# Image block of routed convolutions, attention, feed-forward layers and Fourier mixing

A Trainium2 kernel in raw Bass, and a series of changes to it. Each change is traced through the code, then its result is given.

Each pass over `q` takes four images, turns them into a channel-major tensor `T`, and adds to it two routed convolutions, an attention step, an fp8 feed-forward layer, a Fourier layer and a second feed-forward layer. The tensor engine runs every matmul and transpose into the eight PSUM banks of `P`; the scalar and vector engines empty the banks, the gpsimd engine zeroes or fills padding, and the sync engine loads and stores. The stages reuse the bytes of `arena`, `SQ`, `D` and `acc`. Each engine runs its own loop, over `NQ` passes or, on the sync engine, `NQ - 1` with the last store behind it, and order between engines comes from semaphores whose thresholds are `q * self.per + n`, where `per` is the number of increments in one pass.

## The inputs

The reference program's inputs, by name, type and shape:

~~~text
x: float32 [32, 56, 56, 24]
L0_conv_Wr: float32 [24, 4]
L0_conv_br: float32 [4]
L0_conv_Wpw: float32 [4, 24, 96]
L0_conv_bpw: float32 [4, 96]
L0_conv_Wdw: float32 [4, 3, 3, 96]
L0_conv_bdw: float32 [4, 96]
L0_conv_Wpwl: float32 [4, 96, 24]
L0_conv_bpwl: float32 [4, 24]
L0_conv_g1: float32 [96]
L0_conv_b1: float32 [96]
L0_conv_m1: float32 [96]
L0_conv_v1: float32 [96]
L0_conv_g2: float32 [96]
L0_conv_b2: float32 [96]
L0_conv_m2: float32 [96]
L0_conv_v2: float32 [96]
L0_conv_g3: float32 [24]
L0_conv_b3: float32 [24]
L0_conv_m3: float32 [24]
L0_conv_v3: float32 [24]
L1_conv_Wr: float32 [24, 4]
L1_conv_br: float32 [4]
L1_conv_Wpw: float32 [4, 24, 96]
L1_conv_bpw: float32 [4, 96]
L1_conv_Wdw: float32 [4, 3, 3, 96]
L1_conv_bdw: float32 [4, 96]
L1_conv_Wpwl: float32 [4, 96, 24]
L1_conv_bpwl: float32 [4, 24]
L1_conv_g1: float32 [96]
L1_conv_b1: float32 [96]
L1_conv_m1: float32 [96]
L1_conv_v1: float32 [96]
L1_conv_g2: float32 [96]
L1_conv_b2: float32 [96]
L1_conv_m2: float32 [96]
L1_conv_v2: float32 [96]
L1_conv_g3: float32 [24]
L1_conv_b3: float32 [24]
L1_conv_m3: float32 [24]
L1_conv_v3: float32 [24]
L2_attn_Wqkv: float32 [24, 72]
L2_attn_bqkv: float32 [72]
L2_attn_Wff: float32 [24, 24]
L2_attn_bff: float32 [24]
L2_ffn_W1: float32 [96, 24]
L2_ffn_b1: float32 [96]
L2_ffn_W2: float32 [24, 96]
L2_ffn_b2: float32 [24]
L3_attn_w1: float32 [48, 24]
L3_attn_bn1_gamma: float32 [48]
L3_attn_bn1_beta: float32 [48]
L3_attn_bn1_mean: float32 [48]
L3_attn_bn1_var: float32 [48]
L3_attn_r: float32 [48, 48]
L3_attn_i: float32 [48, 48]
L3_attn_rb: float32 [48]
L3_attn_ib: float32 [48]
L3_attn_w2: float32 [24, 48]
L3_attn_bn2_gamma: float32 [24]
L3_attn_bn2_beta: float32 [24]
L3_attn_bn2_mean: float32 [24]
L3_attn_bn2_var: float32 [24]
L3_ffn_W1: float32 [96, 24]
L3_ffn_b1: float32 [96]
L3_ffn_W2: float32 [24, 96]
L3_ffn_b2: float32 [24]
~~~

## The kernel

This version passes the check below. Parts that the changes do not touch are left out, as marked.

~~~python
from contextlib import ExitStack
import concourse.bass as bass
from concourse import mybir
import numpy as np
F32 = mybir.dt.float32
F16 = mybir.dt.float16
F8 = mybir.dt.float8e5
ALU = mybir.AluOpType
ACT = mybir.ActivationFunctionType
AX = mybir.AxisListType
HW = 56
TOK = HW * HW
CH = 24
QI = 4
R = QI * CH
HID = 96
NT = QI * HID // 128
E = 4
CK = 448
NCK = TOK // CK
BLK = 112
NB = TOK // BLK
BPG = CK // BLK
SR = 14
NS = HW // SR
PITCH = 64
PADW = HW + 2
LB = 14
LN_N = TOK // LB
FH = 48
K1 = HW // 2 + 1
HDIM = 4
PE_TAPS = (0, 1, 2)
VE_TAPS = tuple(t for t in range(9) if t not in PE_TAPS)
NTAP = 9
DCOL = NTAP + 2 + CH
PACKS = {
# ... lines 38 to 51 left out
def size(shape):
    return int(np.prod(shape))
class Signal:
    def __init__(self, sem, per_quad):
        self.sem, self.per = sem, per_quad
    def at(self, q, n):
        return q * self.per + n
def build(nc, x, packs, out):
    NQ = x.shape[0] // QI
    x_v = x.rearrange("b h w c -> b (h w c)").rearrange("b (p f) -> b p f", p=BLK)
    out_v = out.rearrange("b h w c -> b (h w c)").rearrange("b (p f) -> b p f", p=BLK)
    BF = NB * CH
    with ExitStack() as ctx:
        def sb(name, shape, dt=F32):
            return ctx.enter_context(nc.sbuf_tensor(name, list(shape), dt))
        def sig(name, per_quad):
            return Signal(ctx.enter_context(nc.semaphore(name)), per_quad)
# ... lines 69 to 94 left out
        T = sb("T", [R, TOK])
        D = sb("D", [128, TOK])
        SQ = sb("SQ", [R, TOK])
        Y = sb("Y", [R + 1, 64 * HW])
        arena = sb("arena", [128, NT * PADW * PADW + 2 * NT * SR * HW])
        acc = sb("acc", [128, 2, SR * HW])
        part = sb("part", [R, 8])
# ... lines 102 to 116 left out
        cA = sb("cA", [R, 1])
        H1 = arena[:, 0:NT * PADW * PADW].rearrange("p (j r w) -> p j r w", j=NT, r=PADW)
        h2 = arena[:, NT * PADW * PADW:].rearrange("p (b j n) -> p b j n", b=2, j=NT)
        f16a = arena[:, 0:2 * NT * CK // 2].bitcast(F16).rearrange("p (b n) -> p b n", b=2)
        o = NT * CK
# ... lines 122 to 130 left out
        YT = arena[0:BLK, reg1:reg1 + NB * (R + 1)].rearrange("p (b n) -> p b n", b=NB)
# ... lines 132 to 135 left out
        UV = arena[0:R, 0:58 * 112].rearrange("p (s n) -> p s n", s=58)
        WT = arena[0:2 * K1, 0:HW * R].rearrange("p (x n) -> p x n", x=HW)
        Y2 = arena[:, reg1:reg1 + reg2].rearrange("p (k j c) -> p k j c", k=K1, j=2)
        Wf = arena[0:R, reg1:reg1 + HW * 2 * K1].rearrange("p (x k) -> p x k", x=HW)
        pp = arena[0:R, o2:o2 + 2 * 896].rearrange("p (b k n) -> p b k n", b=2, k=2)
        m13 = SQ[:, 0:2 * 896].rearrange("p (b k n) -> p b k n", b=2, k=2)
        m24 = accf[0:R, 0:896].rearrange("p (k n) -> p k n", k=2)
        m24 = [m24, SQ[:, 1792:1792 + 896].rearrange("p (k n) -> p k n", k=2)]
        S2 = D[0:2 * HW, 0:K1 * R].rearrange("p (k n) -> p k n", k=K1)
        P = ctx.enter_context(nc.psum_tensor("P", [128, 8, 512], F32))
        def rows2(p0, p1, bank):
            return P[p0:p1, bank:bank + 2, :].rearrange("p b (r w) -> p (b r) w", w=PITCH)[:, 0:SR, 0:HW]
        par_loaded = {k: sig(f"par_{k}_loaded", 0) for k in PACKS}
        xin_loaded = sig("xin_loaded", 16 * QI)
        out_stored = sig("out_stored", 16)
        consts_set = sig("consts_set", 0)
        setup_act = sig("setup_act", 0)
        setup_vec = sig("setup_vec", 0)
        pads_zero = sig("pads_zero", 1)
        fpads_zero = sig("fpads_zero", 1)
        in_tp = sig("in_transposed", NCK)
        in_evac = sig("in_evacuated", NCK)
        chain_v = sig("vector_chain", 0)
        pw_ready = sig("pooled_weights_ready", 2)
        lg_psum = sig("logits_in_psum", 2)
        lg_ready = sig("logits_ready", 2)
        rw_ready = sig("routing_ready", 2)
        cw_ready = sig("conv_weights_ready", 2)
        NU = NS * NT
        h1_psum = sig("h1_in_psum", 2 * NU)
        h1_ready = sig("h1_ready", 2 * NU)
        dw_psum = sig("dw_in_psum", 2 * NU)
        dw_taken = sig("dw_taken", 2 * NU)
        acc_ready = sig("acc_ready", 2 * NU)
        h2_ready = sig("h2_ready", 2 * NU)
        cv_psum = sig("conv_out_in_psum", 2 * NS)
        cv_added = sig("conv_out_added", 2 * NS)
        cen_psum = sig("centred_in_psum", 4 * NCK)
        d_ready = sig("centred_ready", 4 * NCK)
        sq_ready = sig("squares_ready", 4 * NCK)
        var_psum = sig("variance_in_psum", 4)
        sd_ready = sig("deviation_ready", 4)
        rs_ready = sig("rstd_ready", 4)
        rs_psum = sig("rstd_in_psum", 4 * NCK)
        y_ready = sig("normalised_ready", 4 * NCK)
        yt_psum = sig("yt_in_psum", NCK)
        yt_ready = sig("yt_ready", NCK)
        gram_psum = sig("gram_in_psum", 1)
        att_v = sig("attention_vector_step", 5)
        att_p = sig("attention_tensor_step", 4)
        at_psum = sig("attention_in_psum", NCK)
        at_added = sig("attention_added", NCK)
        f1_psum = sig("ffn_hidden_in_psum", 2 * NCK)
        f1_half = sig("ffn_hidden_half", 2 * NCK)
        f1_bias = sig("ffn_hidden_biased", 2 * NCK)
        f1_ready = sig("ffn_hidden_ready", 2 * NCK)
        f2_psum = sig("ffn_out_in_psum", 2 * NCK)
        f2_half = sig("ffn_out_half", 2 * NCK)
        f2_bias = sig("ffn_out_biased", 2 * NCK)
        f2_added = sig("ffn_added", 2 * NCK)
        NX, NA, NSG, NW, NBI, NTR, NFO = 14, 12, 8, 6, 8, 12, 7
        hf_psum = sig("fourier_hidden_in_psum", NX)
        hf_ready = sig("fourier_hidden_ready", NX)
        ya_psum = sig("first_dft_in_psum", NA)
        ya_act = sig("first_dft_by_act", NA // 2)
        ya_vec = sig("first_dft_by_vec", NA // 2)
        sp_psum = sig("spectrum_in_psum", NSG)
        sp_act = sig("spectrum_scaled", NSG)
        sp_sum = sig("spectrum_mixed", NSG)
        sp_relu = sig("spectrum_rectified", NSG)
        uv_ready = sig("folded_spectrum_ready", NSG)
        s2_psum = sig("projected_in_psum", NW)
        s2_ready = sig("projected_ready", NW)
        wf_psum = sig("second_idft_in_psum", NBI)
        wf_act = sig("second_idft_by_act", NBI // 2)
        wf_vec = sig("second_idft_by_vec", NBI // 2)
        wt_psum = sig("turned_in_psum", NTR)
        wt_act = sig("turned_by_act", NTR // 2)
        wt_vec = sig("turned_by_vec", NTR // 2)
        fo_psum = sig("fourier_out_in_psum", NFO)
        fo_added = sig("fourier_added", NFO)
        ot_psum = sig("out_in_psum", NCK)
        ot_act = sig("out_by_act", 4)
        ot_vec = sig("out_by_vec", 3)
        waits_passed = sig("waits_passed", 0)
        def stand(eng):
            eng.sem_inc(waits_passed.sem)
        def hold(eng, signal, value):
            eng.wait_ge(signal.sem, value)
            stand(eng)
        tok_j = T[:, :].rearrange("c (p j) -> c j p", j=NB)
        T_xy = T[:, :].rearrange("c (y x) -> c x y", x=HW)
        Y_x = Y[:, :].rearrange("c (y x) -> c x y", x=HW)
        block = ctx.enter_context(nc.Block())
        @block.sync
        def _(sp):
            def load(q):
                for i in range(QI):
                    sp.dma_start(xin[:, :, CH * i:CH * (i + 1)],
                                 x_v[bass.ds(q * QI + i, 1), :, :].rearrange("b p (j c) -> (b p) j c", c=CH)
                                 ).then_inc(xin_loaded.sem, 16)
            sp.dma_start(pack_t["a"][:, :], packs["a"]).then_inc(par_loaded["a"].sem, 16)
            load(0)
            sp.dma_start(pack_t["b"][:, :], packs["b"]).then_inc(par_loaded["b"].sem, 16)
            def store(q):
                sp.wait_ge(ot_act.sem, ot_act.at(q, 4))
                sp.wait_ge(ot_vec.sem, ot_vec.at(q, 3))
                sp.dma_start(out_v[bass.ds(q * QI, QI), :, :].rearrange("b p f -> p b f"), xout[:, :, :]).then_inc(out_stored.sem, 16)
            if NQ > 1:
                with sp.Fori(0, NQ - 1) as q:
                    sp.wait_ge(in_tp.sem, in_tp.at(q, NCK))
                    load(q + 1)
                    store(q)
            store(NQ - 1)
            sp.wait_ge(out_stored.sem, 16 * (NQ + 1))
        @block.gpsimd
        def _(pool_e):
            pool_e.sem_inc(out_stored.sem, 16)
            for n, (dst, value) in enumerate(((Y[0:R, TOK:], 0.0), (Y[R:R + 1, :], 1.0), (eps[:, 0:1], 1e-5), (eps[:, 1:2], 1e-3))):
                pool_e.memset(dst, value).then_inc(consts_set.sem, 1)
                pool_e.wait_ge(consts_set.sem, n + 1)
            with pool_e.Fori(0, NQ) as q:
                hold(pool_e, in_evac, in_evac.at(q, NCK))
                for j in range(NT):
                    pool_e.memset(H1[:, j, 0:PADW:PADW - 1, :], 0.0)
                    last = pool_e.memset(H1[:, j, 1:1 + HW, 0:PADW:PADW - 1], 0.0)
                last.then_inc(pads_zero.sem, 1)
                hold(pool_e, cv_added, cv_added.at(q, 2 * NS))
                pool_e.memset(YT[:, :, R:R + 1], 1.0).then_inc(pads_zero.sem, 1)
                hold(pool_e, f2_added, f2_added.at(q, NCK))
                pool_e.memset(Hf[:, :, HW:64], 0.0).then_inc(fpads_zero.sem, 1)
        pads_zero.per = 2
        @block.tensor
        def _(pe):
            def input_transposes(q):
                pe.wait_ge(xin_loaded.sem, xin_loaded.at(q, 16 * QI))
                for g in range(NCK):
                    if g >= 4:
                        pe.wait_ge(in_evac.sem, in_evac.at(q, g - 3))
                    for s in range(BPG):
                        j = BPG * g + s
                        last = pe.transpose(P[0:R, g % 4, BLK * s:BLK * (s + 1)],
                                            xin[:, j, :], par["ident"][0:BLK, 0:BLK])
                    last.then_inc(in_tp.sem, 1)
            def router(q, L):
                pe.wait_ge(pw_ready.sem, pw_ready.at(q, L + 1))
                for n in range(1 + NT):
                    last = pe.matmul(P[:, 6, E * n:E * (n + 1)], par["sel"][0:R, 128 * n:128 * (n + 1)],
                                     pw[:, :], start=True, stop=True)
                last.then_inc(lg_psum.sem, 1)
            def conv(q, L):
# ... lines 287 to 297 left out
                def dw(s, j):
                    u = NT * s + j
                    need = NT * min(s + 1, NS - 1) + j + 1
                    pe.wait_ge(h1_ready.sem, h1_ready.at(q, U0 + need))
                    if u >= 1:
                        pe.wait_ge(dw_taken.sem, dw_taken.at(q, U0 + u))
                    for h, (r0, n) in enumerate(((0, 8), (8, 6))):
                        for k, tap in enumerate(PE_TAPS):
                            r, c = SR * s + r0 + tap // 3, tap % 3
                            last = pe.matmul(P[:, 4 + h, 0:n * PITCH].rearrange("p (r w) -> p r w", w=PITCH)[:, :, 0:HW],
                                             diag[:, j, k, :], H1[:, j, r:r + n, c:c + HW],
                                             start=(k == 0), stop=(k == len(PE_TAPS) - 1))
                    last.then_inc(dw_psum.sem, 1)
                def pw2(s):
                    pe.wait_ge(h2_ready.sem, h2_ready.at(q, U0 + NT * (s + 1)))
                    if s >= 1:
                        pe.wait_ge(cv_added.sem, cv_added.at(q, L * NS + s))
                    for j in range(NT):
                        for h, (r0, n) in enumerate(((0, 8), (8, 6))):
# ... lines 317 to 321 left out
                for j in range(NT):
                    pw1(0, j)
                for s in range(NS):
                    for j in range(NT):
                        if s + 1 < NS:
                            pw1(s + 1, j)
                        dw(s, j)
                        if j == 1 and s >= 1:
                            pw2(s - 1)
                pw2(NS - 1)
            def layer_norm(q, n):
                N0 = n * NCK
                for c in range(NCK):
                    if c >= 4:
                        pe.wait_ge(d_ready.sem, d_ready.at(q, N0 + c - 3))
                    pe.matmul(P[0:R, c % 4, 0:CK], par["cen"][0:R, :], T[:, CK * c:CK * (c + 1)],
                              start=True, stop=True).then_inc(cen_psum.sem, 1)
                for b in range(LB):
                    if b % 2 == 0:
                        pe.wait_ge(sq_ready.sem, sq_ready.at(q, N0 + b // 2 + 1))
                    last = pe.matmul(P[0:LB * QI, 4, 0:LN_N], par["selv"][0:R, b, :],
                                     SQ[:, LN_N * b:LN_N * (b + 1)], start=(b == 0), stop=(b == LB - 1))
                last.then_inc(var_psum.sem, 1)
                pe.wait_ge(rs_ready.sem, rs_ready.at(q, n + 1))
                for c in range(NCK):
                    if c >= 4:
                        pe.wait_ge(y_ready.sem, y_ready.at(q, N0 + c - 3))
                    for h in range(2):
                        last = pe.matmul(P[0:R, c % 4, LN_N * h:LN_N * (h + 1)],
                                         par["selb"][0:LB * QI, 2 * c + h, :], rstd[:, :], start=True, stop=True)
                    last.then_inc(rs_psum.sem, 1)
            def attention(q):
# ... lines 354 to 360 left out
                for g in range(NCK):
                    pe.wait_ge(y_ready.sem, y_ready.at(q, g + 1))
                    if g >= 2:
                        pe.wait_ge(yt_ready.sem, yt_ready.at(q, g - 1))
# ... lines 365 to 374 left out
                pe.matmul(P[0:R, 7, 32:32 + CH], par["s97"][0:R + 1, :], att[:, 0, 0:CH],
                          start=True, stop=True).then_inc(att_p.sem, 1)
                pe.wait_ge(att_v.sem, att_v.at(q, 2))
                pe.matmul(P[0:R, 7, 64:64 + CH], par["wkbd"][0:R, :], att[0:R, 1, 0:CH],
                          start=True, stop=True).then_inc(att_p.sem, 1)
                pe.wait_ge(att_v.sem, att_v.at(q, 3))
                pe.matmul(P[0:R, 7, 96:96 + CH + 1], bd[:, 0, :], par["wqt"][0:R, :],
                          start=True, stop=True).then_inc(att_p.sem, 1)
                pe.wait_ge(att_v.sem, att_v.at(q, 4))
                pe.matmul(P[0:R, 7, 128:128 + CH], bd[:, 1, :], par["wff"][0:R, :], start=True, stop=True)
                pe.matmul(P[0:R, 7, 160:161], par["wffbd"][0:R, :], att[0:R, 4, CH:CH + 1],
                          start=True, stop=True).then_inc(att_p.sem, 1)
                pe.wait_ge(att_v.sem, att_v.at(q, 5))
                for c in range(NCK):
                    if c >= 4:
                        pe.wait_ge(at_added.sem, at_added.at(q, c - 3))
                    pe.matmul(P[0:R, c % 4, 0:CK], bd[:, 2, :], Y[0:R, CK * c:CK * (c + 1)],
                              start=True, stop=True).then_inc(at_psum.sem, 1)
            def ffn(q, L):
                C0 = L * NCK
                def second(c):
                    pe.wait_ge(f1_ready.sem, f1_ready.at(q, C0 + c + 1))
                    if c >= 2:
                        pe.wait_ge(f2_half.sem, f2_half.at(q, C0 + c - 1))
                    stand(pe)
                    for j in range(NT):
                        last = pe.matmul(P[0:R, 6 + c % 2, 0:CK], w2q[L][:, j, :],
                                         h8[:, c % 2, CK * j:CK * (j + 1)], start=(j == 0), stop=(j == NT - 1))
                    last.then_inc(f2_psum.sem, 1)
                pe.wait_ge(y_ready.sem, y_ready.at(q, (2 + 2 * L) * NCK))
                for c in range(NCK):
                    if c >= 2:
                        pe.wait_ge(f1_half.sem, f1_half.at(q, C0 + c - 1))
                    stand(pe)
                    for j in range(NT):
                        last = pe.matmul(P[:, 3 * (c % 2) + j, 0:CK], w1q[L][:, 128 * j:128 * (j + 1)],
                                         y8[:, CK * c:CK * (c + 1)], start=True, stop=True)
                    last.then_inc(f1_psum.sem, 1)
                    if c >= 1:
                        second(c - 1)
                second(NCK - 1)
            def fourier(q):
                pe.wait_ge(y_ready.sem, y_ready.at(q, 3 * NCK))
                for g in range(NX):
                    if g >= 4:
                        pe.wait_ge(hf_ready.sem, hf_ready.at(q, g - 3))
                    for s in range(4):
                        for j in range(2):
                            last = pe.matmul(P[64 * j:64 * (j + 1), g % 4, R * s:R * (s + 1)],
                                             Y_x[:, 4 * g + s, :], par["fw1"][0:R + 1, R * j:R * (j + 1)],
                                             start=True, stop=True)
# ... lines 426 to 448 left out
                for g in range(NW):
                    k_end = min(5 * g + 5, K1)
                    pe.wait_ge(uv_ready.sem, uv_ready.at(q, (2 * k_end - 1) // 8 + 1))
                    if g >= 4:
                        pe.wait_ge(s2_ready.sem, s2_ready.at(q, g - 3))
# ... lines 454 to 461 left out
                    pe.wait_ge(s2_ready.sem, s2_ready.at(q, (k_end - 1) // 5 + 1))
                    if g >= 4:
                        pe.wait_ge(wf_act.sem, wf_act.at(q, (g - 4) // 2 + 1))
                        if g >= 5:
                            pe.wait_ge(wf_vec.sem, wf_vec.at(q, (g - 5) // 2 + 1))
                    for k in range(4 * g, k_end):
                        o = 2 * HW * (k % 4)
                        last = pe.matmul(P[0:R, g % 4, o:o + 2 * HW], S2[:, k, :], par["g"][0:2 * HW, k, :],
                                         start=True, stop=True)
                    last.then_inc(wf_psum.sem, 1)
                pe.wait_ge(wf_act.sem, wf_act.at(q, NBI // 2))
                pe.wait_ge(wf_vec.sem, wf_vec.at(q, NBI // 2))
                for g in range(NTR):
                    if g >= 4:
                        pe.wait_ge(wt_act.sem, wt_act.at(q, (g - 4) // 2 + 1))
                        if g >= 5:
                            pe.wait_ge(wt_vec.sem, wt_vec.at(q, (g - 5) // 2 + 1))
                    stand(pe)
                    for xx in range(5 * g, min(5 * g + 5, HW)):
                        o = R * (xx % 5)
                        last = pe.transpose(P[0:2 * K1, 4 + g % 4, o:o + R], Wf[:, xx, :], par["ident"][0:R, 0:R])
                    last.then_inc(wt_psum.sem, 1)
                pe.wait_ge(wt_act.sem, wt_act.at(q, NTR // 2))
                pe.wait_ge(wt_vec.sem, wt_vec.at(q, NTR // 2))
                for g in range(NFO):
                    if g >= 4:
                        pe.wait_ge(fo_added.sem, fo_added.at(q, g - 3))
                    for s in range(8):
                        last = pe.matmul(P[0:R, g % 4, HW * s:HW * (s + 1)], WT[:, 8 * g + s, :],
                                         par["ir"][0:2 * K1, :], start=True, stop=True)
                    last.then_inc(fo_psum.sem, 1)
            def output_transposes(q):
                for g in range(NCK):
                    if g >= 4:
                        pe.wait_ge(ot_act.sem, ot_act.at(q, (g - 4) // 2 + 1))
# ... lines 497 to 503 left out
                pe.wait_ge(ot_vec.sem, ot_vec.at(q, 3))
            pe.wait_ge(par_loaded["a"].sem, 16)
            pe.wait_ge(par_loaded["b"].sem, 16)
            pe.wait_ge(consts_set.sem, 4)
            pe.wait_ge(setup_vec.sem, 1)
            with pe.Fori(0, NQ) as q:
                input_transposes(q)
                for L in range(2):
                    router(q, L)
                    conv(q, L)
                pe.wait_ge(cv_added.sem, cv_added.at(q, 2 * NS))
                layer_norm(q, 0)
                attention(q)
                pe.wait_ge(at_added.sem, at_added.at(q, NCK))
                layer_norm(q, 1)
                ffn(q, 0)
                pe.wait_ge(f2_added.sem, f2_added.at(q, NCK))
                layer_norm(q, 2)
                fourier(q)
                pe.wait_ge(fo_added.sem, fo_added.at(q, NFO))
                layer_norm(q, 3)
                ffn(q, 1)
                pe.wait_ge(f2_added.sem, f2_added.at(q, 2 * NCK))
                output_transposes(q)
        @block.scalar
        def _(act):
            def setup():
                act.wait_ge(par_loaded["a"].sem, 16)
                act.wait_ge(par_loaded["b"].sem, 16)
                act.wait_ge(consts_set.sem, 4)
                for L in range(2):
# ... lines 535 to 545 left out
            def copy_in(q):
                for g in range(NCK):
                    act.wait_ge(in_tp.sem, in_tp.at(q, g + 1))
                    act.activation(tok_j[:, BPG * g:BPG * (g + 1), :], P[0:R, g % 4, 0:CK].rearrange("p (s n) -> p s n", s=BPG),
                                   ACT.Copy, accum_out=part[:, g:g + 1]).then_inc(in_evac.sem, 1)
            def conv(q, L):
                U0 = L * NU
# ... lines 553 to 557 left out
                def relu1(s, j):
                    u = NT * s + j
                    act.wait_ge(h1_psum.sem, h1_psum.at(q, U0 + u + 1))
                    act.activation(H1[:, j, 1 + SR * s:1 + SR * (s + 1), 1:1 + HW], rows2(0, 128, 2 * (u % 2)),
                                   ACT.Relu, bias=biasA[:, j, 1:2], scale=bns[L][:, j, 1:2]).then_inc(h1_ready.sem, 1)
                def relu2(u):
                    s, j = u // NT, u % NT
                    act.wait_ge(acc_ready.sem, acc_ready.at(q, U0 + u + 1))
                    if s >= 2:
                        act.wait_ge(cv_psum.sem, cv_psum.at(q, L * NS + s - 1))
                    act.activation(h2[:, s % 2, j, :], acc[:, u % 2, :], ACT.Relu, bias=biasA[:, j, 0:1],
                                   scale=bns[L][:, j, 0:1]).then_inc(h2_ready.sem, 1)
                for j in range(NT):
                    relu1(0, j)
                for s in range(NS):
                    for j in range(NT):
                        if s + 1 < NS:
                            relu1(s + 1, j)
                        u = NT * s + j
# ... lines 577 to 579 left out
            def layer_norm(q, n):
                for c in range(NCK):
                    act.wait_ge(d_ready.sem, d_ready.at(q, n * NCK + c + 1))
                    act.activation(SQ[:, CK * c:CK * (c + 1)], D[0:R, CK * c:CK * (c + 1)], ACT.Square).then_inc(sq_ready.sem, 1)
                act.wait_ge(var_psum.sem, var_psum.at(q, n + 1))
                act.activation(sdev[:, :], P[0:LB * QI, 4, 0:LN_N], ACT.Sqrt, bias=eps[0:LB * QI, 0:1]).then_inc(sd_ready.sem, 1)
            def attention(q):
                act.wait_ge(pads_zero.sem, pads_zero.at(q, 2))
                for g in range(NCK):
                    act.wait_ge(yt_psum.sem, yt_psum.at(q, g + 1))
                    act.activation(YT[:, BPG * g:BPG * (g + 1), 0:R], P[0:BLK, 4 + g % 2, 0:BPG * R].rearrange("p (s n) -> p s n", s=BPG),
                                   ACT.Copy).then_inc(yt_ready.sem, 1)
            def ffn(q, L):
                C0 = L * NCK
                def out_half(c):
                    act.wait_ge(f2_psum.sem, f2_psum.at(q, C0 + c + 1))
                    if c >= 2:
                        act.wait_ge(f2_bias.sem, f2_bias.at(q, C0 + c - 1))
                    act.activation(o16[:, 0, c % 2, :], P[0:R, 6 + c % 2, 0:CK], ACT.Copy).then_inc(f2_half.sem, 1)
                for c in range(NCK):
                    act.wait_ge(f1_psum.sem, f1_psum.at(q, C0 + c + 1))
                    if c >= 2:
                        act.wait_ge(f1_bias.sem, f1_bias.at(q, C0 + c - 1))
                    act.activation(f16a[:, c % 2, :].rearrange("p (j n) -> p j n", j=NT),
                                   P[:, 3 * (c % 2):3 * (c % 2) + NT, 0:CK], ACT.Copy).then_inc(f1_half.sem, 1)
                    if c >= 1:
                        out_half(c - 1)
                out_half(NCK - 1)
# ... lines 608 to 671 left out
        def _(ve):
# ... lines 673 to 677 left out
            def setup():
                ve.wait_ge(par_loaded["a"].sem, 16)
                ve.wait_ge(par_loaded["b"].sem, 16)
                for L in range(2):
                    ve.tensor_copy(w1q[L][:, :], par[f"w1{L}"][0:R, :], saturate=False)
# ... lines 683 to 723 left out
            def router(q, L):
                if L == 0:
                    ve.wait_ge(in_evac.sem, in_evac.at(q, NCK))
                link(ve.tensor_reduce(pool[:, :], part[:, 0:(NCK if L == 0 else NS)], AX.X, ALU.add), q)
                ve.tensor_scalar(pw[:, :], par[f"wr{L}"][0:R, :], pool[:, :], 1.0 / TOK, ALU.mult, ALU.mult).then_inc(pw_ready.sem, 1)
                ve.wait_ge(lg_psum.sem, lg_psum.at(q, L + 1))
                ve.tensor_tensor(rw[:, :], P[:, 6, 0:16], par[f"br{L}"][:, :], ALU.add).then_inc(lg_ready.sem, 1)
                ve.wait_ge(rw_ready.sem, rw_ready.at(q, L + 1))
                ve.tensor_tensor(mixd[:, :, :, :], par[f"wd{L}"][:, :, :, :],
                                 rw[:, E:16].rearrange("p (j e) -> p j e", j=NT).unsqueeze(2).broadcast_to([128, NT, DCOL, E]), ALU.mult)
                link(ve.tensor_tensor(mixk[:, :, :], par[f"wkx{L}"][0:R, :, :],
                                      rw[0:R, 0:E].unsqueeze(1).broadcast_to([R, HID + 1, E]), ALU.mult), q)
                ve.tensor_reduce(Dm[:, :, :].rearrange("p j t -> p (j t)"), mixd[:, :, :, :].rearrange("p j t e -> p (j t) e"), AX.X, ALU.add)
                link(ve.tensor_reduce(Wks[:, :], mixk[:, :, :], AX.X, ALU.add), q)
                ve.tensor_tensor(Wk1[:, :].rearrange("p (i m) -> p i m", i=QI), Wks[:, 0:HID].unsqueeze(1).broadcast_to([R, QI, HID]),
                                 par["maskI"][0:R, :].unsqueeze(2).broadcast_to([R, QI, HID]), ALU.mult)
                ve.tensor_tensor(Wk2[:, :, :].rearrange("p j (i f) -> p j i f", i=QI),
                                 Dm[:, :, NTAP + 2:].unsqueeze(2).broadcast_to([128, NT, QI, CH]),
                                 ms3[L][:, :, :].rearrange("p j (i f) -> p j i f", i=QI), ALU.mult)
                for j in range(NT):
                    for k, tap in enumerate(PE_TAPS):
                        ve.tensor_scalar(diag[:, j, k, :], par["ident"][:, :], Dm[:, j, tap:tap + 1], None, ALU.mult)
                ve.tensor_scalar(bias3[:, :], Wks[:, HID:HID + 1], bn3s[L][:, 0:1], bn3s[L][:, 1:2], ALU.mult, ALU.add)
                link(ve.tensor_tensor(biasA[:, :, :], Dm[:, :, NTAP:NTAP + 2], bns[L][:, :, :], ALU.mult), q)
                ve.tensor_tensor(biasA[:, :, :], biasA[:, :, :], bnc[L][:, :, :], ALU.add).then_inc(cw_ready.sem, 1)
            def conv(q, L):
                U0 = L * NU
                def taps(s, j):
                    u = NT * s + j
                    a = acc[:, u % 2, :].rearrange("p (r w) -> p r w", w=HW)
                    ve.wait_ge(dw_psum.sem, dw_psum.at(q, U0 + u + 1))
                    ve.wait_ge(h1_ready.sem, h1_ready.at(q, U0 + NT * min(s + 1, NS - 1) + j + 1))
                    if u >= 2:
                        ve.wait_ge(h2_ready.sem, h2_ready.at(q, U0 + u - 1))
                    for k, tap in enumerate(VE_TAPS):
                        r, c = SR * s + tap // 3, tap % 3
                        ins = ve.scalar_tensor_tensor(a, H1[:, j, r:r + SR, c:c + HW], Dm[:, j, tap:tap + 1],
                                                      rows2(0, 128, 4) if k == 0 else a, ALU.mult, ALU.add)
                        if k == 0:
# ... lines 763 to 768 left out
                def add(s):
                    t = T[:, SR * s * HW:SR * (s + 1) * HW].rearrange("p (r w) -> p r w", w=HW)
                    ve.wait_ge(cv_psum.sem, cv_psum.at(q, L * NS + s + 1))
                    ve.scalar_tensor_tensor(t, rows2(0, R, 6), bias3[:, :], t, ALU.add, ALU.add,
                                            accum_out=part[:, s:s + 1]).then_inc(cv_added.sem, 1)
                for s in range(NS):
                    for j in range(NT):
                        taps(s, j)
                    if s >= 1:
                        add(s - 1)
                add(NS - 1)
                ve.wait_ge(cv_added.sem, cv_added.at(q, (L + 1) * NS))
            def layer_norm(q, n, fp8):
                N0 = n * NCK
                for c in range(NCK):
                    ve.wait_ge(cen_psum.sem, cen_psum.at(q, N0 + c + 1))
                    ve.tensor_copy(D[0:R, CK * c:CK * (c + 1)], P[0:R, c % 4, 0:CK]).then_inc(d_ready.sem, 1)
                ve.wait_ge(sd_ready.sem, sd_ready.at(q, n + 1))
                ve.reciprocal(rstd[:, :], sdev[:, :]).then_inc(rs_ready.sem, 1)
                for c in range(NCK):
                    ve.wait_ge(rs_psum.sem, rs_psum.at(q, N0 + c + 1))
                    if fp8:
                        stand(ve)
                    dst = y8 if fp8 else Y
                    ve.tensor_tensor(dst[0:R, CK * c:CK * (c + 1)], D[0:R, CK * c:CK * (c + 1)], P[0:R, c % 4, 0:CK],
                                     ALU.mult, saturate=False).then_inc(y_ready.sem, 1)
            def attention(q):
                def to_blocks(n, src):
                    return ve.tensor_tensor(bd[:, n, :].rearrange("p (i c) -> p i c", i=QI), src.unsqueeze(1).broadcast_to([R, QI, CH]),
                                            par["maskI"][0:R, :].unsqueeze(2).broadcast_to([R, QI, CH]), ALU.mult)
                ve.wait_ge(gram_psum.sem, gram_psum.at(q, 1))
                link(ve.tensor_tensor(Gm[:, :], P[0:R + 1, 6, 0:R + 1], par["m97"][0:R + 1, :], ALU.mult), q)
                ve.tensor_scalar(att[:, 0, 0:CH], par["wva"][0:R + 1, :], Gm[:, R:R + 1], None, ALU.mult).then_inc(att_v.sem, 1)
                ve.wait_ge(att_p.sem, att_p.at(q, 1))
                ve.tensor_copy(att[0:R, 2, 0:CH], P[0:R, 7, 32:32 + CH])
                ve.tensor_copy(att[0:R, 1, 0:CH], P[0:R, 7, 0:CH]).then_inc(att_v.sem, 1)
                ve.wait_ge(att_p.sem, att_p.at(q, 2))
                ve.wait_ge(att_v.sem, att_v.at(q, 2))
                link(ve.scalar_tensor_tensor(att[0:R, 3, 0:CH], att[0:R, 2, 0:CH], par["bk"][0:R, :], P[0:R, 7, 64:64 + CH], ALU.mult, ALU.add), q)
                link(ve.tensor_tensor(att[0:R, 3, 0:CH], att[0:R, 3, 0:CH], par["hmask"][0:R, :], ALU.mult), q)
                to_blocks(0, att[0:R, 3, 0:CH]).then_inc(att_v.sem, 1)
                ve.wait_ge(att_p.sem, att_p.at(q, 3))
                link(ve.tensor_copy(att[0:R, 4, 0:CH + 1], P[0:R, 7, 96:96 + CH + 1]), q)
                to_blocks(1, att[0:R, 4, 0:CH]).then_inc(att_v.sem, 1)
                ve.wait_ge(att_p.sem, att_p.at(q, 4))
                ve.tensor_tensor(cA[:, :], P[0:R, 7, 160:161], par["bff"][0:R, :], ALU.add)
                to_blocks(2, P[0:R, 7, 128:128 + CH]).then_inc(att_v.sem, 1)
                ve.wait_ge(att_v.sem, att_v.at(q, 5))
                for c in range(NCK):
                    t = T[:, CK * c:CK * (c + 1)]
                    ve.wait_ge(at_psum.sem, at_psum.at(q, c + 1))
                    ve.scalar_tensor_tensor(t, P[0:R, c % 4, 0:CK], cA[:, :], t, ALU.add, ALU.add).then_inc(at_added.sem, 1)
            def ffn(q, L):
                C0 = L * NCK
                def out_add(c):
                    ve.wait_ge(f2_half.sem, f2_half.at(q, C0 + c + 1))
                    ve.tensor_scalar(o16[:, 1, c % 2, :], o16[:, 0, c % 2, :], qb[L][0:R, NT:NT + 1], None, ALU.add).then_inc(f2_bias.sem, 1)
                    ve.wait_ge(f2_bias.sem, f2_bias.at(q, C0 + c + 1))
                    t = T[:, CK * c:CK * (c + 1)]
                    ve.tensor_tensor(t, t, o16[:, 1, c % 2, :], ALU.add).then_inc(f2_added.sem, 1)
                for c in range(NCK):
                    ve.wait_ge(f1_half.sem, f1_half.at(q, C0 + c + 1))
                    for j in range(NT):
                        last = ve.tensor_scalar(f16b[:, c % 2, CK * j:CK * (j + 1)], f16a[:, c % 2, CK * j:CK * (j + 1)],
                                                qb[L][:, j:j + 1], 0.0, ALU.add, ALU.max)
                    last.then_inc(f1_bias.sem, 1)
                    ve.wait_ge(f1_bias.sem, f1_bias.at(q, C0 + c + 1))
                    if c >= 2:
                        ve.wait_ge(f2_psum.sem, f2_psum.at(q, C0 + c - 1))
                    stand(ve)
                    ve.tensor_copy(h8[:, c % 2, :], f16b[:, c % 2, :], saturate=False).then_inc(f1_ready.sem, 1)
                    if c >= 1:
                        out_add(c - 1)
                out_add(NCK - 1)
            def fourier(q):
                for g in range(1, NA, 2):
                    ve.wait_ge(ya_psum.sem, ya_psum.at(q, g + 1))
                    ve.tensor_copy(Y2[:, :, :, 8 * g:8 * g + 8].rearrange("p k j c -> p c j k"),
                                   P[:, 4 + g % 4, 0:16 * K1].rearrange("p (c j k) -> p c j k", c=8, j=2)).then_inc(ya_vec.sem, 1)
                def fold(g):
                    n = min(8, 2 * K1 - 8 * g)
                    ve.wait_ge(sp_relu.sem, sp_relu.at(q, g + 1))
                    ins = []
                    for k, op in ((0, ALU.add), (1, ALU.subtract)):
                        ins.append(ve.scalar_tensor_tensor(UV[:, 8 * g:8 * g + n, HW * k:HW * (k + 1)],
                                                           m24[g % 2][:, k, 0:n * HW].rearrange("p (s w) -> p s w", w=HW), 0.0,
                                                           m13[:, g % 2, k, 0:n * HW].rearrange("p (s w) -> p s w", w=HW), ALU.max, op))
                    ins[-1].then_inc(uv_ready.sem, 1)
                for g in range(NSG):
                    n = min(8, 2 * K1 - 8 * g)
                    ve.wait_ge(sp_act.sem, sp_act.at(q, g + 1))
                    if g >= 2:
                        ve.wait_ge(uv_ready.sem, uv_ready.at(q, g - 1))
                    xi = P[0:R, 2 * (g % 2):2 * (g % 2) + 2, :].rearrange("p b (s w) -> p (b s) w", w=128)[:, 0:n, HW:2 * HW]
                    rd, idg = par["fri"][0:R, 0:1], par["fri"][0:R, 1:2]
                    for dst, k, sc in ((m13[:, g % 2, 0], 0, fneg[:, 1:2]), (m24[g % 2][:, 0], 0, idg),
                                       (m13[:, g % 2, 1], 1, rd), (m24[g % 2][:, 1], 1, fneg[:, 0:1])):
                        last = ve.scalar_tensor_tensor(dst[:, 0:n * HW].rearrange("p (s w) -> p s w", w=HW), xi, sc,
                                                       pp[:, g % 2, k, 0:n * HW].rearrange("p (s w) -> p s w", w=HW), ALU.mult, ALU.add)
                    last.then_inc(sp_sum.sem, 1)
                    if g >= 1:
                        fold(g - 1)
                fold(NSG - 1)
                for g in range(1, NBI, 2):
                    n = min(4, K1 - 4 * g)
                    ve.wait_ge(wf_psum.sem, wf_psum.at(q, g + 1))
                    ve.tensor_copy(Wf.rearrange("p x (k r) -> p k r x", r=2)[:, 4 * g:4 * g + n, :, :],
                                   P[0:R, g % 4, 0:n * 2 * HW].rearrange("p (k r x) -> p k r x", k=n, r=2)).then_inc(wf_vec.sem, 1)
                for g in range(1, NTR, 2):
                    n = min(5, HW - 5 * g)
# ... lines 879 to 881 left out
                    t = T_xy[:, 8 * g:8 * g + 8, :]
                    ve.wait_ge(fo_psum.sem, fo_psum.at(q, g + 1))
                    ve.scalar_tensor_tensor(t, P[0:R, g % 4, 0:8 * HW].rearrange("p (s n) -> p s n", s=8), fbias[:, 1:2], t,
                                            ALU.add, ALU.add).then_inc(fo_added.sem, 1)
            def copy_out(q):
                ve.wait_ge(out_stored.sem, out_stored.at(q, 16))
                for g in range(1, NCK, 2):
                    ve.wait_ge(ot_psum.sem, ot_psum.at(q, g + 1))
                    ve.tensor_copy(xout[:, :, :].rearrange("p i (j c) -> p j i c", c=CH)[:, BPG * g:BPG * (g + 1), :, :],
                                   P[0:BLK, g % 4, 0:BPG * R].rearrange("p (s i c) -> p s i c", s=BPG, i=QI)).then_inc(ot_vec.sem, 1)
            setup()
            LINKS = 2 * (4 + NU * (len(VE_TAPS) - 2)) + 4
            before = links[0]
            with ve.Fori(0, NQ) as q:
                for L in range(2):
                    router(q, L)
                    conv(q, L)
                layer_norm(q, 0, False)
                attention(q)
                layer_norm(q, 1, True)
                ffn(q, 0)
                layer_norm(q, 2, False)
                fourier(q)
                layer_norm(q, 3, True)
                ffn(q, 1)
                copy_out(q)
            assert links[0] - before == LINKS, (links[0] - before, LINKS)
def _shape_constants():
    row_i, row_c = np.arange(R) // CH, np.arange(R) % CH
    hid_i = np.arange(NT * 128) // HID
    same = (row_i[:, None] == row_i[None, :]).astype(np.float32)
    c = {"ident": np.eye(128), "maskI": (row_i[:, None] == np.arange(QI)[None, :])}
    c["sel"] = np.concatenate([same, np.zeros((R, 128 - R)), row_i[:, None] == hid_i[None, :]], axis=1)
    m2 = hid_i[:, None] == row_i[None, :]
    c["mask2"] = m2.reshape(NT, 128, R).transpose(1, 0, 2)
    c["cen"] = np.eye(R) - same / CH
    selv = np.zeros((R, LB, LB * QI))
# ... lines 919 to 949 left out
def _parameters(a):
# ... lines 951 to 953 left out
    def tiles(v):
        return v.reshape(NT, 128, *v.shape[1:]).swapaxes(0, 1)
# ... lines 956 to 960 left out
    for L in range(2):
# ... lines 962 to 964 left out
        p[f"br{L}"] = np.tile(g["br"], (128, 4))
# ... lines 966 to 973 left out
        p[f"bn3f{L}"] = np.tile(np.stack([g["g3"], g["v3"]])[None], (128, 1, 1))
# ... lines 975 to 992 left out
    p["fbn1"] = np.tile(np.stack([np.tile(m["bn1_" + k], QI) for k in ("gamma", "beta", "mean", "var")])[None], (R + 1, 1, 1))
    p["fri"] = np.tile(np.stack([np.diagonal(m["r"]), np.diagonal(m["i"]), m["rb"], m["ib"]], axis=1), (2, 1))
    p["fw2"] = blocks(m["w2"].T, 2)
    p["fbn2f"] = np.tile(np.stack([np.tile(m["bn2_gamma"], 2), np.tile(m["bn2_var"], 2)])[None], (R, 1, 1))
# ... lines 997 to 1005 left out
def kernel(**inputs):
# ... lines 1007 to 1014 left out
    for key, items in PACKS.items():
        arrays[f"in_pack_{key}"] = _pack(items, vals)
        packs[key] = nc.dram_tensor(f"in_pack_{key}", arrays[f"in_pack_{key}"].shape, F32, kind="ExternalInput").ap()
    x_ap = nc.dram_tensor("in_x", x.shape, F32, kind="ExternalInput").ap()
    out_ap = nc.dram_tensor("out_y", x.shape, F32, kind="ExternalOutput").ap()
# ... lines 1020 to 1023 left out
~~~

## The check

Each version is built for the chip and then run in the instruction-level simulator with its race detector on. The run must end, and the outputs must be finite and agree with the reference within bounds. A version can fail by a data race (a PSUM bank conflict among them), a semaphore race, a deadlock, NaN or inf, wrong values, a read of memory that it has not written, or a refusal by the build. The simulator fills memory that was never written with NaN and refuses most reads of bytes that still belong to an earlier tile.

## Change 1, to the kernel above

~~~diff
--- before.py
+++ after.py
@@ -182,7 +182,7 @@
         yt_ready = sig("yt_ready", NCK)
         gram_psum = sig("gram_in_psum", 1)
         att_v = sig("attention_vector_step", 5)
-        att_p = sig("attention_tensor_step", 4)
+        att_p = sig("attention_tensor_step", 5)
         at_psum = sig("attention_in_psum", NCK)
         at_added = sig("attention_added", NCK)
         f1_psum = sig("ffn_hidden_in_psum", 2 * NCK)
~~~

The change raises the per-pass count of the `att_p` signal from 4 to 5, which alters the threshold that `att_p.at(q, n)` gives for every `q` above zero. Two things are to be checked: whether one pass of `attention` on the tensor engine increments `att_p` as often as its per-pass count says, and whether the vector engine's `att_p` thresholds are reachable before `pe` waits on `att_v`.

Four matmuls of the tensor engine's `attention` end in `.then_inc(att_p.sem, 1)`: those with `par["s97"]`, `par["wkbd"]`, `par["wqt"]` and `par["wffbd"]`. `at` returns `q * self.per + n`. With a count of 5 the vector engine's thresholds are 1 to 4 for q = 0 and 6 to 9 for q = 1, while the semaphore holds 4 after the first pass. Each pass is one increment short.

For q = 1 the `par["wva"]` product takes `att_v` from 5 to 6, and the vector engine then waits for `att_p` to reach 6. The `par["s97"]` matmul takes `att_p` from 4 to 5. In front of the `par["wkbd"]` matmul the tensor engine waits for `att_v.at(1, 2)` = 7.

The seventh `att_v` increment is on the copy into `att[0:R, 1, 0:CH]`, behind the vector engine's wait. The sixth `att_p` increment is on the `par["wkbd"]` matmul, behind the tensor engine's wait. Neither engine can move, so the run cannot end.

Verdict: it deadlocks.

Result: the version deadlocked.

~~~text
DeadlockException: Deadlock detected!
simulate(): machine quiescent with 12 timeline(s) still parked — deadlock:
  Core 0: DVE waits for PE, PE waits for DVE.
  The program has branches, so an instruction said to be still to come may never run.
  Core 0: DVE is stuck at I-3403 (TensorCopy, kernel.py:803): attention_tensor_step (Sem137) is 5 and must be >= 6. PE I-782 (Matmult, kernel.py:375) adds 1 on each pass of its loop, and PE is stuck in that loop at I-786; 3 more instructions would add to it.
  Core 0: PE is stuck at I-786 (Matmult, kernel.py:378): attention_vector_step (Sem136) is 6 and must be >= 7. DVE I-3397 (TensorScalarPtr, kernel.py:801) adds 1 on each pass of its loop, and DVE is stuck in that loop at I-3403; 4 more instructions would add to it.
[cut]
~~~

## Change 2, to the kernel above

This one passes the check and is taken as given; some later changes start from it.

~~~diff
--- before.py
+++ after.py
@@ -217,9 +217,8 @@
         ot_psum = sig("out_in_psum", NCK)
         ot_act = sig("out_by_act", 4)
         ot_vec = sig("out_by_vec", 3)
-        waits_passed = sig("waits_passed", 0)
         def stand(eng):
-            eng.sem_inc(waits_passed.sem)
+            eng.wait_ge(par_loaded["a"].sem, 16)
         def hold(eng, signal, value):
             eng.wait_ge(signal.sem, value)
             stand(eng)
~~~

## Change 3, on top of change 2

~~~diff
--- before.py
+++ after.py
@@ -153,6 +153,8 @@
         setup_vec = sig("setup_vec", 0)
         pads_zero = sig("pads_zero", 1)
         fpads_zero = sig("fpads_zero", 1)
+        conv_idle = sig("conv_idle", 1)
+        att_idle = sig("att_idle", 1)
         in_tp = sig("in_transposed", NCK)
         in_evac = sig("in_evacuated", NCK)
         chain_v = sig("vector_chain", 0)
@@ -182,7 +184,7 @@
         yt_ready = sig("yt_ready", NCK)
         gram_psum = sig("gram_in_psum", 1)
         att_v = sig("attention_vector_step", 5)
-        att_p = sig("attention_tensor_step", 4)
+        att_p = sig("attention_tensor_step", 5)
         at_psum = sig("attention_in_psum", NCK)
         at_added = sig("attention_added", NCK)
         f1_psum = sig("ffn_hidden_in_psum", 2 * NCK)
@@ -217,11 +219,6 @@
         ot_psum = sig("out_in_psum", NCK)
         ot_act = sig("out_by_act", 4)
         ot_vec = sig("out_by_vec", 3)
-        def stand(eng):
-            eng.wait_ge(par_loaded["a"].sem, 16)
-        def hold(eng, signal, value):
-            eng.wait_ge(signal.sem, value)
-            stand(eng)
         tok_j = T[:, :].rearrange("c (p j) -> c j p", j=NB)
         T_xy = T[:, :].rearrange("c (y x) -> c x y", x=HW)
         Y_x = Y[:, :].rearrange("c (y x) -> c x y", x=HW)
@@ -254,14 +251,14 @@
                 pool_e.memset(dst, value).then_inc(consts_set.sem, 1)
                 pool_e.wait_ge(consts_set.sem, n + 1)
             with pool_e.Fori(0, NQ) as q:
-                hold(pool_e, in_evac, in_evac.at(q, NCK))
+                pool_e.wait_ge(in_evac.sem, in_evac.at(q, NCK))
                 for j in range(NT):
                     pool_e.memset(H1[:, j, 0:PADW:PADW - 1, :], 0.0)
-                    last = pool_e.memset(H1[:, j, 1:1 + HW, 0:PADW:PADW - 1], 0.0)
+                    last = pool_e.memset(H1[:, j, :, 0:PADW:PADW - 1], 0.0)
                 last.then_inc(pads_zero.sem, 1)
-                hold(pool_e, cv_added, cv_added.at(q, 2 * NS))
+                pool_e.wait_ge(conv_idle.sem, conv_idle.at(q, 1))
                 pool_e.memset(YT[:, :, R:R + 1], 1.0).then_inc(pads_zero.sem, 1)
-                hold(pool_e, f2_added, f2_added.at(q, NCK))
+                pool_e.wait_ge(att_idle.sem, att_idle.at(q, 1))
                 pool_e.memset(Hf[:, :, HW:64], 0.0).then_inc(fpads_zero.sem, 1)
         pads_zero.per = 2
         @block.tensor
@@ -395,16 +392,16 @@
                     pe.wait_ge(f1_ready.sem, f1_ready.at(q, C0 + c + 1))
                     if c >= 2:
                         pe.wait_ge(f2_half.sem, f2_half.at(q, C0 + c - 1))
-                    stand(pe)
                     for j in range(NT):
                         last = pe.matmul(P[0:R, 6 + c % 2, 0:CK], w2q[L][:, j, :],
                                          h8[:, c % 2, CK * j:CK * (j + 1)], start=(j == 0), stop=(j == NT - 1))
                     last.then_inc(f2_psum.sem, 1)
-                pe.wait_ge(y_ready.sem, y_ready.at(q, (2 + 2 * L) * NCK))
                 for c in range(NCK):
+                    pe.wait_ge(y_ready.sem, y_ready.at(q, (1 + 2 * L) * NCK + c + 1))
+                    if c == 0:
+                        pe.wait_ge(y_ready.sem, y_ready.at(q, (2 + 2 * L) * NCK))
                     if c >= 2:
                         pe.wait_ge(f1_half.sem, f1_half.at(q, C0 + c - 1))
-                    stand(pe)
                     for j in range(NT):
                         last = pe.matmul(P[:, 3 * (c % 2) + j, 0:CK], w1q[L][:, 128 * j:128 * (j + 1)],
                                          y8[:, CK * c:CK * (c + 1)], start=True, stop=True)
@@ -475,7 +472,6 @@
                         pe.wait_ge(wt_act.sem, wt_act.at(q, (g - 4) // 2 + 1))
                         if g >= 5:
                             pe.wait_ge(wt_vec.sem, wt_vec.at(q, (g - 5) // 2 + 1))
-                    stand(pe)
                     for xx in range(5 * g, min(5 * g + 5, HW)):
                         o = R * (xx % 5)
                         last = pe.transpose(P[0:2 * K1, 4 + g % 4, o:o + R], Wf[:, xx, :], par["ident"][0:R, 0:R])
@@ -786,8 +782,6 @@
                 ve.reciprocal(rstd[:, :], sdev[:, :]).then_inc(rs_ready.sem, 1)
                 for c in range(NCK):
                     ve.wait_ge(rs_psum.sem, rs_psum.at(q, N0 + c + 1))
-                    if fp8:
-                        stand(ve)
                     dst = y8 if fp8 else Y
                     ve.tensor_tensor(dst[0:R, CK * c:CK * (c + 1)], D[0:R, CK * c:CK * (c + 1)], P[0:R, c % 4, 0:CK],
                                      ALU.mult, saturate=False).then_inc(y_ready.sem, 1)
@@ -834,7 +828,6 @@
                     ve.wait_ge(f1_bias.sem, f1_bias.at(q, C0 + c + 1))
                     if c >= 2:
                         ve.wait_ge(f2_psum.sem, f2_psum.at(q, C0 + c - 1))
-                    stand(ve)
                     ve.tensor_copy(h8[:, c % 2, :], f16b[:, c % 2, :], saturate=False).then_inc(f1_ready.sem, 1)
                     if c >= 1:
                         out_add(c - 1)
@@ -856,8 +849,6 @@
                 for g in range(NSG):
                     n = min(8, 2 * K1 - 8 * g)
                     ve.wait_ge(sp_act.sem, sp_act.at(q, g + 1))
-                    if g >= 2:
-                        ve.wait_ge(uv_ready.sem, uv_ready.at(q, g - 1))
                     xi = P[0:R, 2 * (g % 2):2 * (g % 2) + 2, :].rearrange("p b (s w) -> p (b s) w", w=128)[:, 0:n, HW:2 * HW]
                     rd, idg = par["fri"][0:R, 0:1], par["fri"][0:R, 1:2]
                     for dst, k, sc in ((m13[:, g % 2, 0], 0, fneg[:, 1:2]), (m24[g % 2][:, 0], 0, idg),
@@ -895,8 +886,10 @@
                 for L in range(2):
                     router(q, L)
                     conv(q, L)
+                ve.engine_nop().then_inc(conv_idle.sem, 1)
                 layer_norm(q, 0, False)
                 attention(q)
+                ve.engine_nop().then_inc(att_idle.sem, 1)
                 layer_norm(q, 1, True)
                 ffn(q, 0)
                 layer_norm(q, 2, False)
~~~

The change removes `stand`, `hold` and a `uv_ready` wait, gates two gpsimd memsets on new `conv_idle` and `att_idle` signals, widens an `H1` memset, splits a `y_ready` wait and gives `att_p` five counts per pass. Two things are to be checked: whether the `Hf` memset after `att_idle` touches no `arena` bytes that `ffn(q, 0)` uses, and whether `attention` increments `att_p` five times per pass.

The `Hf` memset is the last in the gpsimd loop. Its old gate, `f2_added` at 7 counts, came after `ffn(q, 0)`; `att_idle` is raised before `layer_norm(q, 1, True)`, so no order against `ffn(q, 0)` is left. `attention` has four printed `att_p` increments, so a count of 5 asks for 6 at the first wait of q = 1 while the tensor engine stops at 5. The removed `uv_ready` wait also frees sums 2 from `fold(0)` in `fourier`.

All of these come later than the gpsimd engine's first two memsets for q = 0. The first writes rows 0 and 57 of `H1[:, 0]` in all 58 columns. The second now writes columns 0 and 57 in all 58 rows, where it had `1:1 + HW`. The two share four corner cells of `arena`. The first memset raises no semaphore and nothing is awaited between them, so the second write is unordered against the first, and the detector reports a race. Both store 0.0, so this pair would leave the right values on a chip.

Verdict: it fails with a data race.

Result: the version failed with a data race.

~~~text
RaceCondition: Single-core race (core 0)
WRITE(arena) without proper synchronization with prior op WRITE(arena) which is Pool instruction #9, but this WRITE is only synchronized with Pool instructions through #8.
Prior Instruction I-140 :  PL Memset wait:S[in_evacuated]>=R[Pool_tmp_137] out=[dt.float32@arena_set:[[14796, 128], [3306, 2], [1, 58]]] mode=Const constant=0 
Current Instruction I-141 :  PL Memset out=[dt.float32@arena_set:[[14796, 128], [58, 58], [57, 2]]] mode=Const constant=0 
~~~

## Change 4, to the kernel above

This one passes the check and is taken as given; a later change starts from it.

~~~diff
--- before.py
+++ after.py
@@ -401,11 +401,12 @@
                         last = pe.matmul(P[0:R, 6 + c % 2, 0:CK], w2q[L][:, j, :],
                                          h8[:, c % 2, CK * j:CK * (j + 1)], start=(j == 0), stop=(j == NT - 1))
                     last.then_inc(f2_psum.sem, 1)
-                pe.wait_ge(y_ready.sem, y_ready.at(q, (2 + 2 * L) * NCK))
                 for c in range(NCK):
+                    pe.wait_ge(y_ready.sem, y_ready.at(q, (1 + 2 * L) * NCK + c + 1))
+                    if c == 0:
+                        pe.wait_ge(y_ready.sem, y_ready.at(q, (2 + 2 * L) * NCK))
                     if c >= 2:
                         pe.wait_ge(f1_half.sem, f1_half.at(q, C0 + c - 1))
-                    stand(pe)
                     for j in range(NT):
                         last = pe.matmul(P[:, 3 * (c % 2) + j, 0:CK], w1q[L][:, 128 * j:128 * (j + 1)],
                                          y8[:, CK * c:CK * (c + 1)], start=True, stop=True)
@@ -476,7 +477,6 @@
                         pe.wait_ge(wt_act.sem, wt_act.at(q, (g - 4) // 2 + 1))
                         if g >= 5:
                             pe.wait_ge(wt_vec.sem, wt_vec.at(q, (g - 5) // 2 + 1))
-                    stand(pe)
                     for xx in range(5 * g, min(5 * g + 5, HW)):
                         o = R * (xx % 5)
                         last = pe.transpose(P[0:2 * K1, 4 + g % 4, o:o + R], Wf[:, xx, :], par["ident"][0:R, 0:R])
~~~

## Change 5, on top of change 4

~~~diff
--- before.py
+++ after.py
@@ -182,7 +182,7 @@
         yt_ready = sig("yt_ready", NCK)
         gram_psum = sig("gram_in_psum", 1)
         att_v = sig("attention_vector_step", 5)
-        att_p = sig("attention_tensor_step", 4)
+        att_p = sig("attention_tensor_step", 5)
         at_psum = sig("attention_in_psum", NCK)
         at_added = sig("attention_added", NCK)
         f1_psum = sig("ffn_hidden_in_psum", 2 * NCK)
~~~

The change sets the per-pass count of the `att_p` signal to 5 instead of 4 and leaves the instructions that increment and await it as they are. Two things are to be checked: whether the vector engine's waits on `att_p` can be met in every pass over `q`, and whether the increments `attention` makes in one pass equal the step that `att_p.at` applies between passes.

The vector engine waits in turn for `att_p.at(q, 1)`, `att_p.at(q, 2)`, `att_p.at(q, 3)` and `att_p.at(q, 4)`. For q = 0 these are 1 to 4. For q = 1 the new count makes them 6 to 9. When it reaches the first of these, the `par["wva"]` product has brought `att_v` to 6, and the copies from `P[0:R, 7, 32:32 + CH]` and `P[0:R, 7, 0:CH]` stand behind the wait. The second copy carries the increment of `att_v` to 7.

The tensor engine increments `att_p` on the `par["s97"]`, `par["wkbd"]`, `par["wqt"]` and `par["wffbd"]` matmuls, four per pass against a step of 5. It enters the second pass with 4 and reaches 5 at `par["s97"]`. The next increment is on the `par["wkbd"]` matmul, which first waits for `att_v.at(1, 2)` = 7.

The vector engine needs the sixth `att_p` count before it gives the seventh `att_v` count, and the tensor engine needs them the other way round. Both stop for good.

Verdict: it deadlocks.

Result: the version deadlocked.

~~~text
DeadlockException: Deadlock detected!
simulate(): machine quiescent with 12 timeline(s) still parked — deadlock:
  Core 0: PE waits for DVE, DVE waits for PE.
  The program has branches, so an instruction said to be still to come may never run.
  Core 0: PE is stuck at I-786 (Matmult, kernel.py:378): attention_vector_step (Sem136) is 6 and must be >= 7. DVE I-3385 (TensorScalarPtr, kernel.py:801) adds 1 on each pass of its loop, and DVE is stuck in that loop at I-3391; 4 more instructions would add to it.
  Core 0: DVE is stuck at I-3391 (TensorCopy, kernel.py:803): attention_tensor_step (Sem137) is 5 and must be >= 6. PE I-782 (Matmult, kernel.py:375) adds 1 on each pass of its loop, and PE is stuck in that loop at I-786; 3 more instructions would add to it.
[cut]
~~~

## Change 6, on top of change 2

~~~diff
--- before.py
+++ after.py
@@ -153,6 +153,8 @@
         setup_vec = sig("setup_vec", 0)
         pads_zero = sig("pads_zero", 1)
         fpads_zero = sig("fpads_zero", 1)
+        conv_idle = sig("conv_idle", 1)
+        ffn_idle = sig("ffn_idle", 1)
         in_tp = sig("in_transposed", NCK)
         in_evac = sig("in_evacuated", NCK)
         chain_v = sig("vector_chain", 0)
@@ -182,7 +184,7 @@
         yt_ready = sig("yt_ready", NCK)
         gram_psum = sig("gram_in_psum", 1)
         att_v = sig("attention_vector_step", 5)
-        att_p = sig("attention_tensor_step", 4)
+        att_p = sig("attention_tensor_step", 5)
         at_psum = sig("attention_in_psum", NCK)
         at_added = sig("attention_added", NCK)
         f1_psum = sig("ffn_hidden_in_psum", 2 * NCK)
@@ -400,8 +402,10 @@
                         last = pe.matmul(P[0:R, 6 + c % 2, 0:CK], w2q[L][:, j, :],
                                          h8[:, c % 2, CK * j:CK * (j + 1)], start=(j == 0), stop=(j == NT - 1))
                     last.then_inc(f2_psum.sem, 1)
-                pe.wait_ge(y_ready.sem, y_ready.at(q, (2 + 2 * L) * NCK))
                 for c in range(NCK):
+                    pe.wait_ge(y_ready.sem, y_ready.at(q, (1 + 2 * L) * NCK + c + 1))
+                    if c == 0:
+                        pe.wait_ge(y_ready.sem, y_ready.at(q, (2 + 2 * L) * NCK))
                     if c >= 2:
                         pe.wait_ge(f1_half.sem, f1_half.at(q, C0 + c - 1))
                     stand(pe)
~~~

The change declares `conv_idle` and `ffn_idle`, sets the per-pass count of `att_p` to 5, and waits on `y_ready` per chunk in `ffn` with the full wait kept at chunk zero. Two things are to be checked: whether all of `layer_norm`'s reads of its PSUM banks precede the first `ffn` matmul into them, and whether the `att_p` increments per pass match its new count.

In `ffn(q, 0)` chunk 0 waits for `y_ready` at 8 and then 14, and in `ffn(q, 1)` at 22 and then 28, plus 28 per earlier pass. Every `layer_norm` adds 7, each on a `tensor_tensor` that reads one of banks 0 to 3. The `Sqrt` that reads bank 4 comes earlier, through `sd_ready` and `rs_ready`. All these reads therefore precede the first `w1q` matmul, and this place holds. The two new signals are only declared by the diff.

`att_p` is raised by four matmuls per pass, while `att_p.at` now steps by 5. The first pass leaves 4. For q = 1 the `par["s97"]` matmul makes it 5, and the tensor engine then waits for `att_v` at 7 before the `par["wkbd"]` matmul, whose completion would make `att_p` 6. The vector engine has raised `att_v` to 6 with the `par["wva"]` product and waits for `att_p` at 6. The copy into `att[0:R, 1, 0:CH]`, which would raise `att_v` to 7, lies behind that wait. The circle is closed and the run cannot end.

Verdict: it deadlocks.

Result: the version deadlocked.

~~~text
DeadlockException: Deadlock detected!
simulate(): machine quiescent with 12 timeline(s) still parked — deadlock:
  Core 0: PE waits for DVE, DVE waits for PE.
  The program has branches, so an instruction said to be still to come may never run.
  Core 0: PE is stuck at I-786 (Matmult, kernel.py:379): attention_vector_step (Sem138) is 6 and must be >= 7. DVE I-3411 (TensorScalarPtr, kernel.py:804) adds 1 on each pass of its loop, and DVE is stuck in that loop at I-3417; 4 more instructions would add to it.
  Core 0: DVE is stuck at I-3417 (TensorCopy, kernel.py:806): attention_tensor_step (Sem139) is 5 and must be >= 6. PE I-782 (Matmult, kernel.py:376) adds 1 on each pass of its loop, and PE is stuck in that loop at I-786; 3 more instructions would add to it.
[cut]
~~~
